# A change to a kernel

A Trainium2 kernel in raw Bass. Each change is traced through the code before it is run; then its result is given, and at the end why.

## The inputs

From the reference program:

~~~python
kernel_name = 'mk_vit_tower_cls_d2_tok_img512_r4_8ba7a3'
~~~

The reference program's inputs, by name, type and shape:

~~~text
x: float32 [64, 3, 224, 224]
cls_tok: float32 [1, 1, 128]
L0_tok_conv_w: float32 [128, 3, 16, 16]
L0_tok_conv_b: float32 [128]
L0_tok_cls_token: float32 [1, 1, 128]
L0_tok_pos_emb: float32 [1, 197, 128]
L0_tok_ln_f: float32 [128]
L0_tok_ln1_0: float32 [128]
L0_tok_qkv_0: float32 [384, 128]
L0_tok_wo_0: float32 [128, 128]
L0_tok_ln2_0: float32 [128]
L0_tok_gate_0: float32 [344, 128]
L0_tok_up_0: float32 [344, 128]
L0_tok_down_0: float32 [128, 344]
L0_tok_ln1_1: float32 [128]
L0_tok_qkv_1: float32 [384, 128]
L0_tok_wo_1: float32 [128, 128]
L0_tok_ln2_1: float32 [128]
L0_tok_gate_1: float32 [344, 128]
L0_tok_up_1: float32 [344, 128]
L0_tok_down_1: float32 [128, 344]
L0_attn_k_w1: float32 [128, 128]
L0_attn_k_b1: float32 [128]
L0_attn_k_w2: float32 [128, 64]
L0_attn_k_b2: float32 [64]
L0_attn_q_w1: float32 [128, 128]
L0_attn_q_b1: float32 [128]
L0_attn_q_w2: float32 [128, 64]
L0_attn_q_b2: float32 [64]
L0_attn_v_w: float32 [128, 128]
L0_attn_v_b: float32 [128]
L0_attn_ln_g: float32 [128]
L0_attn_ln_b: float32 [128]
L0_attn_o_w: float32 [128, 128]
L0_attn_o_b: float32 [128]
L0_ffn_Wr: float32 [128, 8]
L0_ffn_br: float32 [8]
L0_ffn_W1: float32 [8, 128, 512]
L0_ffn_b1: float32 [8, 512]
L0_ffn_W2: float32 [8, 512, 128]
L0_ffn_b2: float32 [8, 128]
L1_attn_tW: float32 [2, 128, 128]
L1_attn_tb: float32 [2, 128]
L1_attn_cW: float32 [2, 128, 128]
L1_attn_cb: float32 [2, 128]
L1_attn_aW: float32 [384]
L1_attn_ab: float32 [1]
L1_attn_frW: float32 [256, 128]
L1_attn_frb: float32 [128]
L1_attn_ffW: float32 [256, 128]
L1_attn_ffb: float32 [128]
L1_ffn_gate_w: float32 [4, 128]
L1_ffn_thr_w: float32 [1, 128]
L1_ffn_fc1_w: float32 [4, 128, 128]
L1_ffn_lora_A: float32 [4, 128, 16]
L1_ffn_lora_B: float32 [4, 16, 128]
L1_ffn_fc2_w: float32 [4, 128, 128]
~~~

## The kernel

This version passes the check below. Parts that the changes do not touch are left out, as marked.

~~~python
import concourse.bass as bass
from concourse import mybir
from contextlib import ExitStack
import numpy as np
P = 128
D = 128
HEADS, DH = 8, 16
PATCH, SIDE = 16, 14
NPATCH = SIDE * SIDE
T = NPATCH + 1
L = T + 1
IMGS = 2
# ... lines 13 to 24 left out
N = IMGS * L
BLK = 32
TINY = 2.0 ** 20
GH = HEADS // 2
HR = GH * DH
# ... lines 30 to 42 left out
CSPEC = [("ident", P), ("centre", D), ("mean", D), ("ones", D), ("hmask", 4), ("smask", 4), ("lowrows", 2), ("sel", P),
# ... lines 44 to 54 left out
def build(nc, iters, patches, weights, experts, consts, out):
# ... lines 56 to 59 left out
    with ctx:
# ... lines 61 to 67 left out
        def c(name, a=0, b=None, rows=P):
            o, n = CAT[name]
            return C[0:rows, o + a:o + (n if b is None else b)]
# ... lines 71 to 86 left out
        lnv = per_stream("lnv", [P, 2, N])
        rs = per_stream("rs", [P, 2, N])
        z = per_stream("z", [P, IMGS, L])
        h = [t[:].rearrange("p i t -> p (i t)")[:, 0:IMGS * T].rearrange("p (i t) -> p i t", i=IMGS) for t in z]
        ql = per_stream("ql", [HR + GH, 2, IMGS, T], f16)
        k1 = per_stream("k1", [P, 2, IMGS, T], f16)
        k2 = per_stream("k2", [HR + GH, 2, IMGS, T], f16)
# ... lines 94 to 103 left out
        IT = IMGS * T
        qmh = view(regA, 0, "h i t", half=True, h=HEADS, i=IMGS, t=T)
        qml = view(regA, HEADS * IT // 2, "h i t", half=True, h=HEADS, i=IMGS, t=T)
        xe = view(regA, 0, "e s n", half=True, e=NE, s=2, n=N)
        sil = view(regB, 0, "j n", j=3, n=IT)
        ff = view(regB, 3 * IT, "j n", j=3, n=IT)
        on = view(regB, 6 * IT, "g n", g=2, n=IT)
        mk = view(regB, 0, "e n", half=True, e=NE, n=N)
        zs = view(regB, NE * N // 2, "s n", half=True, s=2, n=N)
        pt = list(zip(view(regC, 0, "c a t", c=2, a=GH, t=T), view(regB, 2 * IT, "c a t", c=2, a=GH, t=T)))
        qh = view(regC, 2 * IT, "g i t", half=True, g=2, i=IMGS, t=T)
        kt = view(regC, 3 * IT, "g i t", half=True, g=2, i=IMGS, t=T)
        oS = view(regB, 0, "g n", g=2, n=IT)
# ... lines 117 to 122 left out
        zn = view(regA, 6 * N, "one n", one=1, n=N)
# ... lines 124 to 150 left out
        def bank(x, b, n=N, rows=P, a=0, row0=0):
            return ps[x][0][row0:row0 + rows, b, a:a + n]
        def banks(x, b, n, rows=P, a=0):
            return ps[x][0][0:rows, b:b + 2, a:a + n]
        class Signal:
            def __init__(self, name, times=1, by=1, blocks=False, split=False):
                self.sems = [ctx.enter_context(nc.semaphore(f"{name}{x if split else ''}"))
                             for x in range(STREAMS if split else 1)]
                self.times, self.by, self.blocks = times, by, blocks
            def of(self, x):
                return self.sems[x % len(self.sems)]
            def done(self, it, x, k=0):
                if len(self.sems) > 1:
                    return it * (self.times * self.by) + (k + 1) * self.by
                at = x * self.times + k if self.blocks else k * STREAMS + x
                return it * (self.times * STREAMS * self.by) + (at + 1) * self.by
# ... lines 167 to 170 left out
        img_loaded = Signal("img_loaded", 1, 16, split=True)
        emb_mm = Signal("emb_mm")
        emb_ready = Signal("emb_ready")
        img_used = Signal("img_used")
        STEPS = [(i, 2 * g + a) for g in range(2) for i in range(IMGS) for a in range(2)]
        GS = len(STEPS) // 2
        NMAX = 2 * len(STEPS)
# ... lines 178 to 208 stand in the diff
        ff_ready = Signal("ff_ready", 2 * 3)
        down_mm = Signal("down_mm", 2)
        cen_mm = Signal("cen_mm", 5)
        csq_ready = Signal("csq_ready", 5)
# ... lines 213 to 272 left out
        own = Signal("vector_own", CHAIN, split=True)
        EMB1 = 3
        LOADS = 16 * (-(-WTOT // PIECE) - (-CTOT // PIECE))
        XS = range(STREAMS)
# ... lines 277 to 308 left out
        def _(pool):
            with pool.Fori(0, iters) as it:
                for l in range(2):
                    for x in XS:
                        pool.wait_ge(qk_ready.of(x), qk_ready.done(it, x, 4 * l + 3))
                        k2f, ktf = (t[x][0:HR].rearrange("p g i t -> p (g i t)") for t in (k2, kt))
                        nc.gpsimd.tensor_tensor(k2f, ktf, c("ones", 0, 1, rows=HR).broadcast_to([HR, 2 * IT]),
                                                ALU.mult).then_inc(k2_ready.of(x), 1)
                for x in XS:
                    pool.wait_ge(z_ready.of(x), z_ready.done(it, x, 0))
                    nc.gpsimd.tensor_tensor(X[x][:], X[x][:], z[x][:], ALU.add).then_inc(Hz_ready.of(x), 1)
                for x in XS:
                    Xf = X[x][:].rearrange("p i t -> p (i t)")
                    for e in range(NE):
# ... lines 323 to 325 left out
                        nc.gpsimd.tensor_tensor(Xf, Xf, ysel[x][:, e], ALU.add).then_inc(Hy_ready.of(x), 1)
        @block.scalar
        def _(act):
            nc.scalar.preload_act_table_set(LNEXP)
            act.wait_ge(setup_d, 1)
            def rsqrt_of(it, x, k, src, eps, dims=(P, 1)):
                rows = dims[0]
                nc.scalar.activation(lnv[x][0:rows, 0, 0:src.shape[-1]], src, ACT.Ln, bias=eps).then_inc(ln_done.of(x), 1)
                act.wait_ge(ln_done.of(x), ln_done.done(it, x, k))
                nc.scalar.activation(rs[x][0:rows, 0, 0:src.shape[-1]], lnv[x][0:rows, 0, 0:src.shape[-1]],
                                     ACT.Exp, scale=-0.5).then_inc(rs_ready.of(x), 1)
            def rms(it, o, k):
                for x in XS:
                    act.wait_ge(x_ready.of(x), x_ready.done(it, x, o))
                    nc.scalar.activation(sq[x][:, 0:IMGS * T].rearrange("p (i t) -> p i t", i=IMGS),
                                         X[x][:, :, 1:L], ACT.Square).then_inc(sq_ready.of(x), 1)
                for x in XS:
                    act.wait_ge(ms_mm.of(x), ms_mm.done(it, x, o))
                    rsqrt_of(it, x, k, bank(x, 0, IMGS * T), 1e-6)
            def layernorm(it, o, k):
                for x in XS:
                    act.wait_ge(cen_mm.of(x), cen_mm.done(it, x, o))
                    nc.scalar.activation(sq[x][:, :], bank(x, 0), ACT.Square).then_inc(csq_ready.of(x), 1)
                for x in XS:
                    act.wait_ge(var_mm.of(x), var_mm.done(it, x, o))
                    rsqrt_of(it, x, k, bank(x, 1), 1e-5)
# ... lines 352 to 364 stand in the diff
                        act.wait_ge(v_mm.of(x), v_mm.done(it, x, l))
                        for cc, (_, m) in enumerate(TC):
                            last = nc.scalar.copy(va[x][0:m, :, cc, :, 0:DH],
                                                  bank(x, 3, 512, rows=m).rearrange("p (i c h d) -> p i c h d", i=IMGS, c=2, h=HEADS)[:, :, cc])
                        last.then_inc(v_ready.of(x), 1)
                    for g in range(2):
                        for x in XS:
                            act.wait_ge(nmT_mm.of(x), nmT_mm.done(it, x, 2 * l + g))
# ... lines 373 to 378 stand in the diff
                                    last = nc.scalar.activation(pt[x][s // 2 % 2][0:m, cc, 2 * (s % 2):2 * (s % 2) + 2].rearrange("p a t -> p (a t)"),
# ... lines 380 to 394 stand in the diff
                            act.wait_ge(gu_mm.of(x), gu_mm.done(it, x, 3 * l + j))
# ... lines 396 to 403 stand in the diff
                    nc.scalar.activation(gel[x][:, 0], bank(x, 2), ACT.Gelu, bias=w("k_b1"))
                    nc.scalar.activation(gel[x][:, 1], bank(x, 3), ACT.Gelu, bias=w("q_b1")).then_inc(gel_ready.of(x), 1)
                nc.scalar.preload_act_table_set(LNEXP)
                for x in XS:
                    act.wait_ge(kq2_mm.of(x), kq2_mm.done(it, x))
                    for s, b in enumerate(("k_b2", "q_b2")):
                        last = nc.scalar.activation(kq[x][:, s].rearrange("p i t -> p (i t)"), bank(x, 2 + s, rows=KD),
                                                    ACT.Identity, bias=w(b, rows=KD))
                    last.then_inc(kq_ready.of(x), 1)
# ... lines 413 to 425 stand in the diff
                for x in XS:
                    act.wait_ge(ohT_mm.of(x), ohT_mm.done(it, x))
                    nc.scalar.copy(ohT[x][:], bank(x, 3, rows=2 * NE))
                    nc.scalar.mul(ohTs[x][:], bank(x, 3, rows=2 * NE), SC).then_inc(ohT_ready.of(x), 1)
                for e in range(NE):
                    for x in XS:
                        act.wait_ge(mk_mm.of(x), mk_mm.done(it, x, e))
                        nc.scalar.copy(mk[x][:, e], bank(x, 2 + e % 2)).then_inc(mk_ready.of(x), 1)
                for x in XS:
# ... lines 435 to 441 stand in the diff
                        act.wait_ge(tc_mm.of(x), tc_mm.done(it, x, i))
                        if i:
                            act.wait_ge(xh_ready.of(x), xh_ready.done(it, x, 0))
# ... lines 445 to 447 left out
                for x in XS:
                    act.wait_ge(xT_mm.of(x), xT_mm.done(it, x))
                    for cc, (_, m) in enumerate(LC):
                        last = nc.scalar.copy(xTS[x][0:m, :, cc],
                                              bank(x, 2, 512, rows=m).rearrange("p (i c d) -> p i c d", i=IMGS, c=2)[:, :, cc])
                    last.then_inc(xT_ready.of(x), 1)
                for x in XS:
                    act.wait_ge(am_ready.of(x), am_ready.done(it, x))
                    for i in range(IMGS):
                        for cc, (_, m) in enumerate(LC):
                            last = nc.scalar.activation(aS[x][0:m, i, cc], aS[x][0:m, i, cc], ACT.Exp,
# ... lines 459 to 461 left out
                for x in XS:
                    act.wait_ge(pT_mm.of(x), pT_mm.done(it, x))
                    for cc, (_, m) in enumerate(LC):
                        last = nc.scalar.copy(pTS[x][0:m, :, cc], banks(x, 0, L, rows=m, a=cc * L))
                    last.then_inc(pT_ready.of(x), 1)
                for x in XS:
                    act.wait_ge(att_mm.of(x), att_mm.done(it, x))
                    nc.scalar.copy(att[x], bank(x, 3)).then_inc(att_ready.of(x), 1)
                nc.scalar.preload_act_table(ACT.Sigmoid)
                for x in XS:
                    act.wait_ge(gate_mm.of(x), gate_mm.done(it, x))
# ... lines 473 to 479 stand in the diff
                    for e in range(E2):
                        act.wait_ge(h2_mm.of(x), h2_mm.done(it, x, e))
                        nc.scalar.activation(hid[x][:, e], bank(x, e % 2), ACT.Relu).then_inc(h2_ready.of(x), 1)
                for x in XS:
                    act.wait_ge(wr_mm.of(x), wr_mm.done(it, x))
                    nc.scalar.copy(wr[x], bank(x, 2, rows=E2 * R2)).then_inc(wr_ready.of(x), 1)
        @block.vector
        def _(dve):
# ... lines 488 to 491 left out
            for x in XS:
                V.memset(va[x][:], 1.0)
                V.memset(k2[x][HR:], 1.0)
            V.tensor_scalar(w1row[:], c("ones", 0, 1).broadcast_to([P, L]), w("aw", 0, 1), None, ALU.mult)
            V.tensor_scalar(owg[:], w("o_w"), w("ln_g"), None, ALU.mult)
            for l in range(2):
                V.tensor_scalar(w(f"qkv{l}", 0, 2 * D), w(f"qkv{l}", 0, 2 * D), w(f"ln1_{l}"), DH ** -0.5, ALU.mult, ALU.mult)
                V.tensor_scalar(w(f"qkv{l}", 2 * D), w(f"qkv{l}", 2 * D), w(f"ln1_{l}"), None, ALU.mult)
                V.tensor_scalar(w(f"gate{l}"), w(f"gate{l}"), w(f"ln2_{l}"), None, ALU.mult)
                V.tensor_scalar(w(f"up{l}"), w(f"up{l}"), w(f"ln2_{l}"), None, ALU.mult)
            V.tensor_scalar(w("pos", 1), w("pos", 1), w("conv_b"), None, ALU.add)
            V.tensor_scalar(w("pos", 0, 1), w("pos", 0, 1), w("cls_token"), None, ALU.add)
            for k, (reg, _) in enumerate(EXPERT_PIECES):
                dst, a = (W1s, W2s)[k // 2], (k % 2) * PIECE
                dve.wait_ge(stage_loaded, 16 * len(EXPERT_PIECES))
                V.tensor_scalar(dst[:, 0, a:a + PIECE], reg[:, 0:PIECE], SC, None, ALU.mult)
            V.tensor_scalar(b1s[:], w("b1", rows=2 * NE), SC, None, ALU.mult)
            V.tensor_scalar(b2s[:], w("b2", rows=2 * NE), SC, None, ALU.mult)
            for name in ("b1", "b2"):
                last = V.tensor_scalar(w(name, rows=2 * NE), w(name, rows=2 * NE), SC, None, ALU.mult)
            last.then_inc(setup_d, 1)
            dve.wait_ge(setup_d, 1)
            for k, (reg, _) in enumerate(EXPERT_PIECES):
                dst, a = (W1s, W2s)[k // 2], (k % 2) * PIECE
                V.scalar_tensor_tensor(dst[:, 1, a:a + PIECE], reg[:, 0:PIECE], SC, dst[:, 0, a:a + PIECE],
                                       ALU.mult, ALU.subtract)
            V.scalar_tensor_tensor(b1s[:], b1s[:], c("lowrows", 1, 2, rows=2 * NE), w("b1", rows=2 * NE), ALU.mult, ALU.add)
            V.scalar_tensor_tensor(b2s[:], b2s[:], c("lowrows", 1, 2, rows=2 * NE), w("b2", rows=2 * NE), ALU.mult, ALU.add)
# ... lines 520 to 522 left out
            V.tensor_scalar(obp[:], bank(0, 0, 1), w("o_b"), None, ALU.add)
            V.tensor_copy(G[:], bank(0, 1, D, rows=E2 * R2)).then_inc(setup_d, 1)
            def embed(it, x):
                dve.wait_ge(emb_mm.of(x), emb_mm.done(it, x))
                V.tensor_tensor(img[x][:, 0].rearrange("p (i t) -> p i t", i=IMGS),
                                bank(x, 3, IMGS * NPATCH).rearrange("p (i t) -> p i t", i=IMGS),
                                w("pos", 1).unsqueeze(1).broadcast_to([P, IMGS, NPATCH]), ALU.add).then_inc(emb_ready.of(x), 1)
            for x in XS:
                embed(0, x)
            with dve.Fori(0, iters) as it:
# ... lines 533 to 537 left out
                def scale_h(o, k):
                    for x in XS:
                        dve.wait_ge(rs_ready.of(x), rs_ready.done(it, x, k))
                        V.tensor_tensor(h[x], X[x][:, :, 1:L],
                                        rs[x][:, 0, 0:IMGS * T].rearrange("p (i t) -> p i t", i=IMGS),
                                        ALU.mult).then_inc(h_ready.of(x), 1)
                def add_x(x, b, sig, k, r, at=1):
                    dve.wait_ge(sig.of(x), sig.done(it, x, k))
                    V.tensor_tensor(X[x][:, :, at:L], X[x][:, :, at:L],
                                    bank(x, b, IMGS * (L - at)).rearrange("p (i t) -> p i t", i=IMGS),
                                    ALU.add).then_inc(r[0].of(x), 1)
                def scale_z(o, k, dst):
                    for x in XS:
                        dve.wait_ge(rs_ready.of(x), rs_ready.done(it, x, k))
                        V.tensor_tensor(dst[x][:].rearrange("p i t -> p (i t)") if dst is z else dst[x][:],
                                        bank(x, 0), rs[x][:, 0], ALU.mult).then_inc(z_ready.of(x), 1)
                for x in XS:
                    dve.wait_ge(emb_ready.of(x), emb_ready.done(it, x))
# ... lines 556 to 606 stand in the diff
                            V.tensor_tensor(ff[x][0:m, j], sil[x][0:m, j], bank(x, (2 * j + 1) % 4, IMGS * T, rows=m),
                                            ALU.mult).then_inc(ff_ready.of(x), 1)
# ... lines 609 to 620 stand in the diff
                        src = bank(x, 0, 512, rows=m).rearrange("p (i c d) -> p i c d", i=IMGS, c=2)
                        last = V.tensor_tensor(vS[x][0:m, :, cc], src[:, :, cc],
                                               w("v_b", rows=m).unsqueeze(1).broadcast_to([m, IMGS, D]), ALU.add)
                    last.then_inc(v0_ready.of(x), 1)
                for x in XS:
                    dve.wait_ge(kq_ready.of(x), kq_ready.done(it, x))
                    kqf = kq[x].rearrange("p s i t -> p s (i t)")
                    V.tensor_tensor(kqs[x], kqf, kqf, ALU.mult).then_inc(kqs_ready.of(x), 1)
                for x in XS:
# ... lines 630 to 636 stand in the diff
                    dve.wait_ge(sc_mm.of(x), sc_mm.done(it, x))
                    for a, n, m in ((0, L, P), (L, LC[1][1], LC[1][1])):
# ... lines 639 to 651 stand in the diff
                    def flat(k):
                        return g[:, k].rearrange("p c e -> p (c e)")
                    def spread(k):
                        return lgs[x][:, k].unsqueeze(2).broadcast_to([TK, NTK, NE])
                    then(x, V.tensor_tensor(flat(0), bank(x, 2, NTK * NE, rows=TK), w("br", rows=TK), ALU.add))
                    then(x, V.tensor_reduce(lgs[x][:, 0], g[:, 0], AX.X, ALU.max))
                    then(x, V.tensor_tensor(g[:, 1], g[:, 0], spread(0), ALU.is_ge))
                    then(x, V.tensor_tensor(flat(2), flat(1), c("iota", rows=TK), ALU.mult))
# ... lines 660 to 667 left out
                for e in range(NE):
                    for x in XS:
                        dve.wait_ge(mk_ready.of(x), mk_ready.done(it, x, e))
                        V.tensor_tensor(xe[x][:, e], zs[x], mk[x][:, e].unsqueeze(1).broadcast_to([P, 2, N]), ALU.mult).then_inc(xe_ready.of(x), 1)
# ... lines 672 to 675 left out
                for x in XS:
                    for e in range(NE):
                        dve.wait_ge(y_mm.of(x), y_mm.done(it, x, e))
                        V.scalar_tensor_tensor(ysel[x][:, e], bank(x, e % 4), SC ** -2, mk[x][:, e], ALU.mult, ALU.mult).then_inc(ysel_ready.of(x), 1)
                for x in XS:
                    Xf = X[x][:].rearrange("p i t -> p (i t)")
# ... lines 682 to 688 stand in the diff
                        dve.wait_ge(tc_ready.of(x), tc_ready.done(it, x, i))
                        then(x, V.tensor_tensor(dS[x], tS[x], src, ALU.subtract))
                        then(x, V.tensor_tensor(dS[x], dS[x], cS[x], ALU.mult))
                        V.tensor_tensor(xh[x][:, i].rearrange("p i t -> p (i t)"), dS[x], src, ALU.add).then_inc(xh_ready.of(x), 1)
                for x in XS:
                    dve.wait_ge(xh_ready.of(x), xh_ready.done(it, x, 1))
                    V.tensor_scalar(xw[x], xh[x][:, 1], w("aw", 2, 3), w("aw", 1, 2), ALU.mult, ALU.add).then_inc(xw_ready.of(x), 1)
                for x in XS:
                    dve.wait_ge(pair_mm.of(x), pair_mm.done(it, x))
                    for cc, (_, m) in enumerate(LC):
                        last = V.tensor_scalar(aS[x][0:m, :, cc], banks(x, 0, L, rows=m, a=cc * L), w("ab", rows=m), 0.0, ALU.add, ALU.max)
# ... lines 700 to 703 left out
                for x in XS:
# ... lines 705 to 708 left out
                    for cc, (_, m) in enumerate(LC):
                        last = V.tensor_tensor(aS[x][0:m, :, cc], aS[x][0:m, :, cc],
                                               am[x][0:m, 2, :, cc].unsqueeze(2).broadcast_to([m, IMGS, L]), ALU.mult)
                    last.then_inc(p_ready.of(x), 1)
                for x in XS:
                    dve.wait_ge(gate_ready.of(x), gate_ready.done(it, x))
                    zf = z[x][:].rearrange("p i t -> p (i t)")
                    Xf = X[x][:].rearrange("p i t -> p (i t)")
                    V.tensor_tensor(cS[x], cS[x], zf, ALU.mult)
# ... lines 718 to 724 stand in the diff
                    dve.wait_ge(gl_mm.of(x), gl_mm.done(it, x))
                    g, s = gl[x], gs[x]
                    lo = bank(x, 2, NTK * (E2 + 1), rows=TK).rearrange("p (c e) -> p c e", c=NTK)
                    def over(k, n=E2):
                        return s[:, k].unsqueeze(2).broadcast_to([TK, NTK, n])
                    V.tensor_scalar(g[:, 0, :, E2:], lo[:, :, E2:], -1.0, None, ALU.mult)
# ... lines 731 to 733 left out
                    V.tensor_reduce(s[:, 1], g[:, 1, :, 0:E2], AX.X, ALU.add)
                    then(x, V.tensor_scalar(s[:, 2], g[:, 1, :, E2], 1.0, None, ALU.add))
                    then(x, V.reciprocal(s[:, 3:5], s[:, 1:3]))
                    then(x, V.tensor_tensor(g[:, 2, :, 0:E2], g[:, 1, :, 0:E2], over(3), ALU.mult))
                    then(x, V.scalar_tensor_tensor(g[:, 2, :, 0:E2], over(4), -1.0 / E2, g[:, 2, :, 0:E2], ALU.mult, ALU.add))
                    then(x, V.tensor_scalar(g[:, 3, :, 0:E2], g[:, 2, :, 0:E2], 0.0, None, ALU.max))
                    then(x, V.tensor_reduce(s[:, 5], g[:, 3, :, 0:E2], AX.X, ALU.add))
                    then(x, V.scalar_tensor_tensor(s[:, 6], s[:, 5], 0.0, s[:, 5], ALU.is_equal, ALU.add))
                    then(x, V.reciprocal(s[:, 7], s[:, 6]))
                    V.tensor_tensor(wrep[x][:], g[:, 3, :, 0:E2].unsqueeze(3).broadcast_to([TK, NTK, E2, R2]),
                                    s[:, 7].unsqueeze(2).unsqueeze(3).broadcast_to([TK, NTK, E2, R2]),
                                    ALU.mult).then_inc(wv_ready.of(x), 1)
                for x in XS:
                    dve.wait_ge(wr_ready.of(x), wr_ready.done(it, x))
                    dve.wait_ge(lo_mm.of(x), lo_mm.done(it, x))
                    V.tensor_tensor(low[x], wr[x], bank(x, 3, rows=E2 * R2), ALU.mult).then_inc(low_ready.of(x), 1)
                for x in XS:
                    dve.wait_ge(ro_mm.of(x), ro_mm.done(it, x))
                    V.tensor_tensor(outS[x], X[x][:].rearrange("p i t -> p (i t)"), bank(x, 0), ALU.add).then_inc(out_ready.of(x), 1)
# ... lines 753 to 755 left out
        def _(pe):
# ... lines 757 to 776 left out
            with pe.Fori(0, iters) as it:
                def wait(x, sig, k=0):
                    pe.wait_ge(sig.of(x), sig.done(it, x, k))
                def unit(x, b, lhsT, rhs, sig=None, rows=P, n=N):
                    r = mm(bank(x, b, n, rows=rows), lhsT, rhs, start=True, stop=True)
                    if sig is not None:
                        r.then_inc(sig.of(x), 1)
                def mean_square(o):
                    for x in XS:
                        wait(x, sq_ready, o)
                        unit(x, 0, c("mean"), sq[x][:, 0:IMGS * T], ms_mm, n=IMGS * T)
                def layernorm(o, src, sig, k):
                    for x in XS:
                        wait(x, sig, k)
                        unit(x, 0, c("centre"), src(x), cen_mm)
                    for x in XS:
                        wait(x, csq_ready, o)
                        unit(x, 1, c("mean"), sq[x][:], var_mm)
                for l in range(2):
                    mean_square(2 * l)
                    for k, b in enumerate((1, 2, 3, 0)):
                        for x in XS:
                            if k == 0:
                                wait(x, h_ready, 2 * l)
                            unit(x, b, w(f"qkv{l}", D * k, D * k + D), flat(h[x]), qk_mm, n=IT)
# ... lines 802 to 807 left out
                    def row_scores(x, s, b, cc):
                        (i, hp), (t0, m) = STEPS[s], TC[cc]
                        for a in range(2):
                            last = mm(bank(x, b, T, rows=m, a=a * T), qmh[x][:, 2 * hp + a, i, t0:t0 + m], k1[x][:, hp // 2, i],
                                      start=True, stop=True)
                        return last
# ... lines 814 to 820 stand in the diff
                    def as_rows(x, g):
                        wait(x, max_ready, NMAX * l + (NMAX // 2 - 1 if g == 0 else NMAX - 1))
                        for i in range(IMGS):
                            for tc, (t0, m) in enumerate(TC):
                                last = mm(bank(x, 3 * g, m, rows=GH, a=i * T + t0, row0=HR), nm[x][0:m, i, tc, GH * g:GH * g + GH],
                                          identb[0:m, 0:m], start=True, stop=True, tile_position=(0, HR))
                        last.then_inc(nmT_mm.of(x), 1)
                    for n in range(NMAX // 2):
# ... lines 829 to 838 stand in the diff
                        as_rows(x, 0)
                    for x in XS:
                        second_maxima(x, 0, 0)
                    def scores(x, s):
# ... lines 843 to 850 stand in the diff
                            mm(bank(x, cc, 2 * T, rows=ms), k1[x][:, hp // 2, i, s0:s0 + ms], qmh[x][:, 2 * hp:2 * hp + 2, i],
                               start=True, stop=False)
                            last = mm(bank(x, cc, 2 * T, rows=ms), k2[x][:, hp // 2, i, s0:s0 + ms],
                                      qml[x][0:HR + GH, 2 * hp:2 * hp + 2, i], start=False, stop=True)
                        last.then_inc(score_mm.of(x), 1)
                    def values(x, s):
                        i, g = STEPS[s][0], STEPS[s][1] // 2
                        wait(x, exp_ready, 8 * l + s)
                        for cc, (_, m) in enumerate(TC):
# ... lines 860 to 866 stand in the diff
                        for s in range(GS * g, GS * g + GS):
                            end = s == GS * g + GS - 1
                            scores(1, s)
                            if g == 0 and s:
# ... lines 871 to 882 left out
                                second_maxima(1, s, 1)
                            if end:
                                values(0, s)
                                if g == 0:
# ... lines 887 to 899 stand in the diff
                    mean_square(2 * l + 1)
                    for j, (f0, m) in enumerate(FCH):
                        for x in XS:
# ... lines 903 to 907 left out
                            unit(x, b, w(f"gate{l}", f0, f0 + m), flat(h[x]), None, m, IMGS * T)
                            unit(x, b + 1, w(f"up{l}", f0, f0 + m), flat(h[x]), gu_mm, m, IMGS * T)
# ... lines 910 to 916 left out
                layernorm(0, lambda x: flat(X[x][:]), x_ready, 5)
                for x in XS:
                    wait(x, z_ready, 0)
                    unit(x, 2, w("k_w1"), flat(z[x][:]))
                    unit(x, 3, w("q_w1"), flat(z[x][:]), kq1_mm)
# ... lines 922 to 926 left out
                for x in XS:
                    wait(x, gel_ready)
                    unit(x, 2, w("k_w2"), gel[x][:, 0], rows=KD)
                    unit(x, 3, w("q_w2"), gel[x][:, 1], kq2_mm, rows=KD)
                for x in XS:
                    wait(x, kqs_ready)
                    wait(x, v0_ready)
                    for s in range(2):
                        unit(x, s, c("ones", rows=KD), kqs[x][:, s], nn_mm if s else None)
# ... lines 936 to 949 left out
                layernorm(1, lambda x: rS[x], r_ready, 0)
                for x in XS:
                    wait(x, z_ready, 1)
                    unit(x, 2, owg[:], zn[x], ao_mm)
                layernorm(2, lambda x: flat(X[x][:]), H_ready, 0)
# ... lines 955 to 966 left out
                for e in range(NE):
                    for x in XS:
# ... lines 969 to 972 left out
                        unit(x, 2 + e % 2, expselb[:, e], ohT[x][0:NE], mk_mm)
# ... lines 974 to 985 left out
                for x in XS:
                    for e in range(NE):
                        if e >= 4:
                            wait(x, ysel_ready, e - 4)
                        for j in range(NJ):
# ... lines 991 to 993 left out
                            for ws, hp in ((0, 0), (0, 1), (1, 0)):
                                last = mm(bank(x, e % 4), W2s[:, ws, o:o + D], hs[x][:, j, hp],
                                          start=(j == 0 and ws == 0 and hp == 0), stop=(j == NJ - 1 and ws == 1))
                        last.then_inc(y_mm.of(x), 1)
                    wait(x, ysel_ready, 4)
                    unit(x, 0, b2s[:], ohTs[x][:], y_mm)
                layernorm(3, lambda x: flat(X[x][:]), H_ready, 1)
                for i in range(2):
                    for x in XS:
                        wait(x, z_ready if i == 0 else xh_ready, 3 if i == 0 else 0)
                        src = flat(z[x][:]) if i == 0 else flat(xh[x][:, 0])
                        unit(x, 2 - 2 * i, w("tW", D * i, D * i + D), src)
                        unit(x, 3 - 2 * i, w("cW", D * i, D * i + D), src, tc_mm)
# ... lines 1007 to 1044 left out
                for x in XS:
                    wait(x, H_ready, 2)
                    unit(x, 0, c("centre"), flat(X[x][:]), cen_mm)
                embed(it + 1, 1, range(EMB1))
                for x in XS:
                    wait(x, csq_ready, 4)
                    unit(x, 1, c("mean"), sq[x][:], var_mm)
                embed(it + 1, 1, range(EMB1, KP))
                for x in XS:
# ... lines 1054 to 1058 left out
                    for e in range(E2):
                        if e >= 2:
                            wait(x, h2_ready, e - 2)
                        unit(x, e % 2, w("fc1", D * e, D * e + D), zf, h2_mm)
# ... lines 1063 to 1074 left out
                for x in XS:
                    wait(x, low_ready)
                    unit(x, 0, G[:], low[x], ro_mm)
def arrange(inp):
# ... lines 1079 to 1093 left out
    for l in range(2):
        qkv = g[f"L0_tok_qkv_{l}"].T
        put(f"qkv{l}", np.concatenate([qkv[:, HR * k:HR * k + HR] for k in range(4) for _ in range(2)] + [qkv[:, 2 * D:]], axis=1))
# ... lines 1097 to 1149 left out
    k["hmask"] = np.tile(np.repeat(np.eye(GH), DH, axis=0), (2, 1))
    k["smask"] = np.zeros((P, GH))
    k["smask"][0:HR] = k["hmask"][0:HR]
    k["smask"][HR:HR + GH] = np.eye(GH)
    k["lowrows"] = np.zeros((P, 2))
    k["lowrows"][HR:, 0] = -1.0
    k["lowrows"][NE:2 * NE, 1] = -1.0
    sel = np.zeros((P, P))
    for q in range(4):
        sel[BLK * q + DH, BLK * q:BLK * q + BLK] = 1.0
    k["sel"] = sel
# ... lines 1161 to 1185 left out
~~~

## The check

Each version is built for the chip and then run in the instruction-level simulator with its race detector on. The run must end, and the outputs must be finite and agree with the reference within bounds. A version can fail by a data race, a semaphore race, a deadlock, NaN or inf, wrong values, a read of memory that it has not written, or a refusal by the build. The simulator fills memory that was never written with NaN and refuses most reads of bytes that still belong to an earlier tile.

## Change 1, to the kernel above

~~~diff
--- before.py
+++ after.py
@@ -178,31 +178,33 @@
         x_ready = Signal("x_ready", 1 + 4 + 1)
         sq_ready = Signal("sq_ready", 5)
         ms_mm = Signal("ms_mm", 5)
-        ln_done = Signal("ln_done", 5 + 2 + 5 + 1)
-        rs_ready = Signal("rs_ready", 5 + 2 + 5 + 1)
+        ln_done = Signal("ln_done", 5 + 5 + 1)
+        rs_ready = Signal("rs_ready", 5 + 5 + 1)
         h_ready = Signal("h_ready", 4)
         qk_mm = Signal("qk_mm", 2 * 4)
         v_mm = Signal("v_mm", 2)
         qk_ready = Signal("qk_ready", 2 * 4)
-        k1_ready = Signal("k1_ready", 2)
+        k1_ready = Signal("k1_ready", 2 * 2)
         k2_ready = Signal("k2_ready", 2)
         nmT_mm = Signal("nmT_mm", 2 * 2)
         nmT_ready = Signal("nmT_ready", 2 * 2)
-        qml_ready = Signal("qml_ready", 2 * 2)
+        qml_ready = Signal("qml_ready", 2 * 4)
         stage_loaded = ctx.enter_context(nc.semaphore("experts_loaded"))
         zh_ready = Signal("zh_ready")
         hh_ready = Signal("hh_ready", NJ, blocks=True)
         v_ready = Signal("v_ready", 2)
         qm_ready = Signal("qm_ready", 2)
-        qm1_ready = Signal("qm1_ready", 2)
+        qm1_ready = Signal("qm1_ready", 2 * 2)
         max_mm = Signal("max_mm", 2 * NMAX)
         max_ready = Signal("max_ready", 2 * NMAX)
         score_mm = Signal("score_mm", 2 * 8)
         exp_ready = Signal("exp_ready", 2 * 8)
-        pv_mm = Signal("pv_mm", 2)
-        o_ready = Signal("o_ready", 2)
-        sum_mm = Signal("sum_mm", 2)
-        on_ready = Signal("on_ready", 2)
+        pv_mm = Signal("pv_mm", 2 * 2)
+        o_ready = Signal("o_ready", 2 * 2)
+        sum_mm = Signal("sum_mm", 2 * 2)
+        lsum_ready = Signal("lsum_ready", 2 * 2, split=True)
+        rsum_ready = Signal("rsum_ready", 2 * 2, split=True)
+        on_ready = Signal("on_ready", 2 * 2, split=True)
         wo_mm = Signal("wo_mm", 2)
         gu_mm = Signal("gu_mm", 2 * 3)
         sil_ready = Signal("sil_ready", 2 * 3)
@@ -352,13 +354,17 @@
             with act.Fori(0, iters) as it:
                 nc.scalar.preload_act_table_set(LNEXP)
                 for l in range(2):
-                    rms(it, 2 * l, 3 * l)
+                    rms(it, 2 * l, 2 * l)
                     for k, (dst, g, b) in enumerate(((qh, 0, 1), (qh, 1, 2), (kt, 0, 3), (kt, 1, 0))):
                         for x in XS:
                             act.wait_ge(qk_mm.of(x), qk_mm.done(it, x, 4 * l + k))
                             nc.scalar.copy(dst[x][:, g].rearrange("p i t -> p (i t)"), bank(x, b, IT)).then_inc(qk_ready.of(x), 1)
                     for x in XS:
                         act.wait_ge(qk_ready.of(x), qk_ready.done(it, x, 4 * l + 3))
+                        for a in range(2, GH):
+                            last = nc.scalar.activation(qmh[x][:, a], qh[x][:, 0], ACT.Copy, scale=c("hmask", a, a + 1))
+                        last.then_inc(qm1_ready.of(x), 1)
+                    for x in XS:
                         for a in range(GH):
                             last = nc.scalar.activation(qmh[x][:, GH + a], qh[x][:, 1], ACT.Copy, scale=c("hmask", a, a + 1))
                         last.then_inc(qm1_ready.of(x), 1)
@@ -373,6 +379,10 @@
                             nc.scalar.copy(ql[x][HR:HR + GH, g].rearrange("p i t -> p (i t)"),
                                            bank(x, 3 * g, IT, rows=GH, row0=HR)).then_inc(nmT_ready.of(x), 1)
                         for s in range(GS * g, GS * g + GS):
+                            if s == GS + 1:
+                                for x in XS:
+                                    act.wait_ge(pv_mm.of(x), pv_mm.done(it, x, 2 * l))
+                                    nc.scalar.copy(oS[x][:, 0], bank(x, 2, IT)).then_inc(o_ready.of(x), 1)
                             for x in XS:
                                 act.wait_ge(score_mm.of(x), score_mm.done(it, x, 8 * l + s))
                                 for cc, (_, m) in enumerate(TC):
@@ -380,15 +390,17 @@
                                                                 bank(x, cc, 2 * T, rows=m), ACT.Exp)
                                 last.then_inc(exp_ready.of(x), 1)
                     for x in XS:
-                        act.wait_ge(pv_mm.of(x), pv_mm.done(it, x, l))
-                        nc.scalar.copy(oS[x], banks(x, 2, IMGS * T)).then_inc(o_ready.of(x), 1)
-                    for x in XS:
-                        act.wait_ge(sum_mm.of(x), sum_mm.done(it, x, l))
-                        nc.scalar.activation(lnv[x][:, :, 0:IMGS * T], banks(x, 0, IMGS * T), ACT.Ln).then_inc(ln_done.of(x), 1)
-                        act.wait_ge(ln_done.of(x), ln_done.done(it, x, 3 * l + 1))
-                        nc.scalar.activation(rs[x][:, :, 0:IMGS * T], lnv[x][:, :, 0:IMGS * T], ACT.Exp,
-                                             scale=-1.0).then_inc(rs_ready.of(x), 1)
-                    rms(it, 2 * l + 1, 3 * l + 2)
+                        act.wait_ge(pv_mm.of(x), pv_mm.done(it, x, 2 * l + 1))
+                        nc.scalar.copy(oS[x][:, 1], bank(x, 3, IT)).then_inc(o_ready.of(x), 1)
+                    for x in XS:
+                        for g in range(2):
+                            act.wait_ge(sum_mm.of(x), sum_mm.done(it, x, 2 * l + g))
+                            nc.scalar.activation(lnv[x][:, g, 0:IT], bank(x, g, IT), ACT.Ln).then_inc(lsum_ready.of(x), 1)
+                        for g in range(2):
+                            act.wait_ge(lsum_ready.of(x), lsum_ready.done(it, x, 2 * l + g))
+                            nc.scalar.activation(rs[x][:, g, 0:IT], lnv[x][:, g, 0:IT], ACT.Exp,
+                                                 scale=-1.0).then_inc(rsum_ready.of(x), 1)
+                    rms(it, 2 * l + 1, 2 * l + 1)
                     nc.scalar.preload_act_table(ACT.Silu)
                     for j, (_, m) in enumerate(FCH):
                         for x in XS:
@@ -396,8 +408,8 @@
                             nc.scalar.activation(sil[x][0:m, j], bank(x, (2 * j) % 4, IMGS * T, rows=m),
                                                  ACT.Silu).then_inc(sil_ready.of(x), 1)
                     nc.scalar.preload_act_table_set(LNEXP)
-                rms(it, 4, 6)
-                layernorm(it, 0, 7)
+                rms(it, 4, 4)
+                layernorm(it, 0, 5)
                 nc.scalar.preload_act_table(ACT.Gelu)
                 for x in XS:
                     act.wait_ge(kq1_mm.of(x), kq1_mm.done(it, x))
@@ -413,13 +425,13 @@
                 for x in XS:
                     act.wait_ge(nmax_ready.of(x), nmax_ready.done(it, x))
                     nc.scalar.activation(lnv[x][0:KD], kqs[x], ACT.Ln, scale=TINY).then_inc(ln_done.of(x), 1)
-                    act.wait_ge(ln_done.of(x), ln_done.done(it, x, 8))
+                    act.wait_ge(ln_done.of(x), ln_done.done(it, x, 6))
                     nc.scalar.activation(rs[x][0:KD], lnv[x][0:KD], ACT.Exp, scale=-0.5).then_inc(rs_ready.of(x), 1)
                 for x in XS:
                     act.wait_ge(r_mm.of(x), r_mm.done(it, x))
                     nc.scalar.copy(rS[x], bank(x, 0)).then_inc(r_ready.of(x), 1)
-                layernorm(it, 1, 9)
-                layernorm(it, 2, 10)
+                layernorm(it, 1, 7)
+                layernorm(it, 2, 8)
                 for x in XS:
                     act.wait_ge(z_ready.of(x), z_ready.done(it, x, 2))
                     nc.scalar.copy(zs[x][:, 0], z[x][:].rearrange("p i t -> p (i t)")).then_inc(zh_ready.of(x), 1)
@@ -435,7 +447,7 @@
                     for j in range(NJ):
                         act.wait_ge(hid_mm.of(x), hid_mm.done(it, x, j))
                         nc.scalar.activation(hs[x][:, j, 0], bank(x, j), ACT.Relu).then_inc(hh_ready.of(x), 1)
-                layernorm(it, 3, 11)
+                layernorm(it, 3, 9)
                 nc.scalar.preload_act_table(ACT.Sigmoid)
                 for i in range(2):
                     for x in XS:
@@ -473,7 +485,7 @@
                     nc.scalar.activation(tS[x], bank(x, 2), ACT.Sigmoid, bias=w("ffb"))
                     nc.scalar.activation(cS[x], bank(x, 0), ACT.Sigmoid, bias=w("frb")).then_inc(gate_ready.of(x), 1)
                 nc.scalar.preload_act_table_set(LNEXP)
-                layernorm(it, 4, 12)
+                layernorm(it, 4, 10)
                 for x in XS:
                     act.wait_ge(gd_ready.of(x), gd_ready.done(it, x))
                     nc.scalar.activation(gl[x][:, 1], gl[x][:, 0], ACT.Exp).then_inc(ge_ready.of(x), 1)
@@ -556,51 +568,52 @@
                     V.tensor_copy(X[x][:, :, 2:L], img[x][:, 0].rearrange("p (i t) -> p i t", i=IMGS)).then_inc(img_used.of(x), 1)
                     V.tensor_copy(X[x][:, :, 1:2], w("pos", 0, 1).unsqueeze(1).broadcast_to([P, IMGS, 1])).then_inc(x_ready.of(x), 1)
                 for l in range(2):
-                    scale_h(2 * l, 3 * l)
+                    scale_h(2 * l, 2 * l)
                     for g in range(2):
                         for x in XS:
                             dve.wait_ge(qk_ready.of(x), qk_ready.done(it, x, 4 * l + g))
                             qlg, qhg = (t[x][0:HR, g].rearrange("p i t -> p (i t)") for t in (ql, qh))
                             V.tensor_tensor(qlg, bank(x, 1 + g, IT, rows=HR), qhg, ALU.subtract)
                             if g == 0:
-                                for a in range(GH):
+                                for a in range(2):
                                     last = V.tensor_scalar(qmh[x][:, a], qh[x][:, 0], c("hmask", a, a + 1), None, ALU.mult)
                                 last.then_inc(qm_ready.of(x), 1)
                     for g in range(2):
                         for x in XS:
                             dve.wait_ge(qk_ready.of(x), qk_ready.done(it, x, 4 * l + 2 + g))
                             k1g, ktg = (t[x][:, g].rearrange("p i t -> p (i t)") for t in (k1, kt))
-                            last = V.scalar_tensor_tensor(k1g, ktg, c("lowrows", 0, 1), bank(x, 3 - 3 * g, IT), ALU.mult, ALU.add)
-                            if g:
-                                last.then_inc(k1_ready.of(x), 1)
+                            V.scalar_tensor_tensor(k1g, ktg, c("lowrows", 0, 1), bank(x, 3 - 3 * g, IT),
+                                                   ALU.mult, ALU.add).then_inc(k1_ready.of(x), 1)
                     def maxima(x, s, b, cc):
                         (i, hp), m = STEPS[s], TC[cc][1]
                         return V.tensor_reduce(nm[x][0:m, i, cc, 2 * hp:2 * hp + 2],
                                                bank(x, b, 2 * T, rows=m).rearrange("p (a t) -> p a t", a=2),
                                                AX.X, ALU.max, negate=True)
-                    def masked_low(x, g):
-                        dve.wait_ge(nmT_ready.of(x), nmT_ready.done(it, x, 2 * l + g))
-                        for a in range(GH):
-                            last = V.tensor_scalar(qml[x][0:HR + GH, GH * g + a], ql[x][:, g],
-                                                   c("smask", a, a + 1, rows=HR + GH), None, ALU.mult)
-                        last.then_inc(qml_ready.of(x), 1)
+                    def masked_low(g):
+                        for pair in range(2):
+                            for x in XS:
+                                if pair == 0:
+                                    dve.wait_ge(nmT_ready.of(x), nmT_ready.done(it, x, 2 * l + g))
+                                for a in (2 * pair, 2 * pair + 1):
+                                    last = V.tensor_scalar(qml[x][0:HR + GH, GH * g + a], ql[x][:, g],
+                                                           c("smask", a, a + 1, rows=HR + GH), None, ALU.mult)
+                                last.then_inc(qml_ready.of(x), 1)
                     for n in range(NMAX):
                         if n == NMAX // 2 + 1:
-                            for x in XS:
-                                masked_low(x, 0)
+                            masked_low(0)
                         for x in XS:
                             dve.wait_ge(max_mm.of(x), max_mm.done(it, x, NMAX * l + n))
-                            maxima(x, n // 2, n % 3 if n < NMAX // 2 else 3, n % 2).then_inc(max_ready.of(x), 1)
-                    for x in XS:
-                        masked_low(x, 1)
+                            maxima(x, n // 2, (n + 1) % 3 if n < NMAX // 2 else 3, n % 2).then_inc(max_ready.of(x), 1)
+                    masked_low(1)
                     if l == 0:
                         dve.wait_ge(stored, it * (16 * STREAMS) + 16 * STREAMS)
                     for x in XS:
-                        dve.wait_ge(rs_ready.of(x), rs_ready.done(it, x, 3 * l + 1))
-                        V.tensor_tensor(on[x], oS[x], rs[x][:, :, 0:IMGS * T], ALU.mult).then_inc(on_ready.of(x), 1)
+                        for g in range(2):
+                            dve.wait_ge(rsum_ready.of(x), rsum_ready.done(it, x, 2 * l + g))
+                            V.tensor_tensor(on[x][:, g], oS[x][:, g], rs[x][:, g, 0:IT], ALU.mult).then_inc(on_ready.of(x), 1)
                     for x in XS:
                         add_x(x, 2, wo_mm, l, (x_ready,))
-                    scale_h(2 * l + 1, 3 * l + 2)
+                    scale_h(2 * l + 1, 2 * l + 1)
                     for j, (_, m) in enumerate(FCH):
                         for x in XS:
                             dve.wait_ge(sil_ready.of(x), sil_ready.done(it, x, 3 * l + j))
@@ -609,12 +622,12 @@
                     for x in XS:
                         add_x(x, 2, down_mm, l, (x_ready,))
                 for x in XS:
-                    dve.wait_ge(rs_ready.of(x), rs_ready.done(it, x, 6))
+                    dve.wait_ge(rs_ready.of(x), rs_ready.done(it, x, 4))
                     V.scalar_tensor_tensor(X[x][:, :, 1:L], X[x][:, :, 1:L], w("ln_f"),
                                            rs[x][:, 0, 0:IMGS * T].rearrange("p (i t) -> p i t", i=IMGS),
                                            ALU.mult, ALU.mult)
                     V.tensor_copy(X[x][:, :, 0:1], w("cls_tok").unsqueeze(1).broadcast_to([P, IMGS, 1])).then_inc(x_ready.of(x), 1)
-                scale_z(0, 7, z)
+                scale_z(0, 5, z)
                 for x in XS:
                     dve.wait_ge(v0_mm.of(x), v0_mm.done(it, x))
                     for cc, (_, m) in enumerate(LC):
@@ -630,7 +643,7 @@
                     dve.wait_ge(nn_mm.of(x), nn_mm.done(it, x))
                     V.tensor_scalar(kqs[x], banks(x, 0, N, rows=KD), 1e-24, None, ALU.max).then_inc(nmax_ready.of(x), 1)
                 for x in XS:
-                    dve.wait_ge(rs_ready.of(x), rs_ready.done(it, x, 8))
+                    dve.wait_ge(rs_ready.of(x), rs_ready.done(it, x, 6))
                     kqf = kq[x].rearrange("p s i t -> p s (i t)")
                     V.scalar_tensor_tensor(kqf, kqf, TINY ** 0.5, rs[x][0:KD], ALU.mult, ALU.mult).then_inc(kqn_ready.of(x), 1)
                 for x in XS:
@@ -639,13 +652,13 @@
                         last = V.tensor_tensor(As[x][0:m, :, a:a + n], banks(x, 2, n, rows=m, a=a),
                                                c("causal", a, a + n, rows=m).unsqueeze(1).broadcast_to([m, IMGS, n]), ALU.mult)
                     last.then_inc(As_ready.of(x), 1)
-                scale_z(1, 9, zn)
+                scale_z(1, 7, zn)
                 for x in XS:
                     dve.wait_ge(ao_mm.of(x), ao_mm.done(it, x))
                     dve.wait_ge(Hz_ready.of(x), Hz_ready.done(it, x))
                     Xf = X[x][:].rearrange("p i t -> p (i t)")
                     V.scalar_tensor_tensor(Xf, bank(x, 2), obp[:], Xf, ALU.add, ALU.add).then_inc(H_ready.of(x), 1)
-                scale_z(2, 10, z)
+                scale_z(2, 8, z)
                 for x in XS:
                     dve.wait_ge(rt_mm.of(x), rt_mm.done(it, x))
                     g = lg[x]
@@ -682,7 +695,7 @@
                     dve.wait_ge(y_mm.of(x), y_mm.done(it, x, NE))
                     dve.wait_ge(Hy_ready.of(x), Hy_ready.done(it, x, NE - 1))
                     V.scalar_tensor_tensor(Xf, bank(x, 0), SC ** -2, Xf, ALU.mult, ALU.add).then_inc(H_ready.of(x), 1)
-                scale_z(3, 11, z)
+                scale_z(3, 9, z)
                 for i in range(2):
                     for x in XS:
                         src = (z[x][:] if i == 0 else xh[x][:, 0]).rearrange("p i t -> p (i t)")
@@ -718,7 +731,7 @@
                     then(x, V.tensor_tensor(tS[x], tS[x], tS[x], ALU.mult))
                     then(x, V.tensor_tensor(tS[x], tS[x], cS[x], ALU.add))
                     V.tensor_tensor(Xf, Xf, tS[x], ALU.add).then_inc(H_ready.of(x), 1)
-                scale_z(4, 12, z)
+                scale_z(4, 10, z)
                 for x in XS:
                     embed(it + 1, x)
                 for x in XS:
@@ -814,7 +827,7 @@
                     def second_maxima(x, s, cc):
                         n = NMAX // 2 + 2 * s + cc
                         if s == 0 and cc == 0:
-                            wait(x, qm1_ready, l)
+                            wait(x, qm1_ready, 2 * l + 1)
                             wait(x, v_ready, l)
                         wait(x, max_ready, NMAX * l + n - 1)
                         row_scores(x, GS + s, 3, cc).then_inc(max_mm.of(x), 1)
@@ -829,10 +842,13 @@
                         for x in XS:
                             if n == 0:
                                 wait(x, qm_ready, l)
-                                wait(x, k1_ready, l)
+                                wait(x, k1_ready, 2 * l)
+                            elif n == 2:
+                                wait(x, qm1_ready, 2 * l)
+                                wait(x, k1_ready, 2 * l + 1)
                             elif n >= 3:
                                 wait(x, max_ready, NMAX * l + n - 3)
-                            row_scores(x, n // 2, n % 3, n % 2).then_inc(max_mm.of(x), 1)
+                            row_scores(x, n // 2, (n + 1) % 3, n % 2).then_inc(max_mm.of(x), 1)
                             if n == 2:
                                 values_in(x)
                     for x in XS:
@@ -843,8 +859,8 @@
                         i, hp = STEPS[s]
                         if s == 0:
                             wait(x, k2_ready, l)
-                        if s % GS == 0:
-                            wait(x, qml_ready, 2 * l + s // GS)
+                        if s % GS < 2:
+                            wait(x, qml_ready, 4 * l + hp)
                         if s:
                             wait(x, exp_ready, 8 * l + s - 1)
                         for cc, (s0, ms) in enumerate(TC):
@@ -860,7 +876,7 @@
                             for a in range(GH):
                                 last = mm(bank(x, 2 + g, T, rows=BLK, a=i * T, row0=BLK * a), va[x][0:m, i, cc, GH * g + a],
                                           pt[x][s // 2 % 2][0:m, cc, a], start=(cc == 0), stop=(cc == 1), tile_position=(0, BLK * a))
-                        if s == len(STEPS) - 1:
+                        if s % GS == GS - 1:
                             last.then_inc(pv_mm.of(x), 1)
                     for g in range(2):
                         scores(0, GS * g)
@@ -887,13 +903,15 @@
                                     for x in XS:
                                         as_rows(x, 1)
                                 values(1, s)
-                    for x in XS:
-                        wait(x, o_ready, l)
+                    for g in range(2):
+                        for x in XS:
+                            if g == 0:
+                                wait(x, exp_ready, 8 * l + 7)
+                            wait(x, o_ready, 2 * l + g)
+                            unit(x, g, c("sel"), oS[x][:, g], sum_mm, n=IMGS * T)
+                    for x in XS:
                         for g in range(2):
-                            unit(x, g, c("sel"), oS[x][:, g], sum_mm if g else None, n=IMGS * T)
-                    for x in XS:
-                        wait(x, on_ready, l)
-                        for g in range(2):
+                            wait(x, on_ready, 2 * l + g)
                             last = mm(bank(x, 2, IMGS * T), w(f"wo{l}", D * g, D * g + D), on[x][:, g],
                                       start=(g == 0), stop=(g == 1))
                         last.then_inc(wo_mm.of(x), 1)
~~~

### Trace

1. The diff, hunk by hunk.
   - Signals: `ln_done` and `rs_ready` go from 13 to 11 per trip. `k1_ready`, `qm1_ready`, `pv_mm`, `o_ready`, `sum_mm` and `on_ready` go to 4, and `qml_ready` to 8. `lsum_ready` and `rsum_ready` are new. They and `on_ready` are split per stream.
   - ACT head: heads 2 and 3 of `qmh` now come from ACT, with their own `qm1_ready` increment.
   - ACT exp loop: at `s == GS + 1`, bank 2 is copied to `oS[:,0]`.
   - ACT tail: bank 3 goes to `oS[:,1]`, then Ln and Exp run per group.
   - ACT and DVE elsewhere: rms, layernorm and `scale_z` indices are renumbered.
   - DVE: heads 0 and 1 only, `k1_ready` per group, `masked_low(g)` by pair, maxima bank `(n + 1) % 3`, `on` per group.
   - PE: waits at n = 0 and n = 2, bank `(n + 1) % 3`, `qml_ready` for `s % GS < 2`, `pv_mm` at s = 3 and 7, sums per group, `on_ready` per group.

2. Shared signals without `blocks=True` use `at = k * STREAMS + x`, so each of their producers should increment k-major, x-minor.
   - `qm1_ready`: one x loop for k = 2l, then another for 2l+1. `k1_ready`: g outer, x inner. `qml_ready`: g, pair, x, so k = 4l+2g+pair.
   - `o_ready`: an x loop at s = 5, then an x loop after the steps. `sum_mm`: g outer, x inner.
   - `pv_mm`: `values(0, s)` and `values(1, s)` both stand under `if end:`, giving (0,3), (1,3), (0,7), (1,7).
   - Every order matches its formula. `on_ready`, `lsum_ready` and `rsum_ready` are produced x outer, g inner, which does not match the shared formula, but they are split, with `done = it*4 + k + 1`. Closed.

3. Renumbering. Production order on ACT is rms 0 to 3 in the layers, rms 4, layernorm 5, the kq norm 6, then layernorms 7, 8, 9, 10: eleven in all. Consumers: `scale_h(2 * l, 2 * l)`, `scale_h(2 * l + 1, 2 * l + 1)`, wait 4, `scale_z(0, 5, z)`, wait 6, then `scale_z` 7, 8, 9, 10. They agree one for one.

4. Who writes `qmh` before `row_scores` reads it? With GS = 4, steps 0 to 3 have hp 0, 1, 0, 1. So n = 0, 1 read heads 0, 1 and n = 2, 3 read heads 2, 3.
   - n = 0 waits `qm_ready` (DVE heads 0, 1); n = 2 waits `wait(x, qm1_ready, 2 * l)` (ACT heads 2, 3). n = 4 to 7 repeat those heads for image 1.
   - Second half: hp 2, 3 need heads 4 to 7, and `wait(x, qm1_ready, 2 * l + 1)` covers them.
   - The ACT source `qh[:,0]` precedes `qk_ready` 4l+3, which ACT waits on. In the second ACT loop the wait is gone, but the first loop's x = 1 wait is the larger count. Closed.
   - The old `qmh` bytes: PE's earlier reads precede its `qk_mm`, which ACT has met. Earlier DVE uses of regA precede `h_ready`, which those matmuls wait for.

5. Banks under the rotated maxima. Projections sit in banks 1, 2, 3, 0 for k = 0 to 3.
   - n = 0 writes bank 1 and n = 1 bank 2. DVE reads them in the `ql` subtractions, all ahead of the g = 0 `k1` instruction in the queue. The Trainium skill's PSUM page gives that engine's queue as strict FIFO, and a DVE instruction reached its `k1_ready` increment only after the earlier ones. ACT's copies of those banks fed `qk_ready`, on which DVE waited. So `k1_ready` 2l frees both; n = 1 needs no wait of its own.
   - n = 2 writes bank 0, read by the g = 1 `k1` instruction. `wait(x, k1_ready, 2 * l + 1)` frees it.
   - n = 3 writes bank 1 and waits max n-3 = 0, which used bank 1. n = 7 writes bank 2 and waits max 4, also bank 2. DVE uses the same `(n + 1) % 3`.
   - `as_rows(x, 0)` writes bank 0 after max 7, which covers the reads of banks 0, 1, 2 by n = 5, 6, 7. `values_in` after n = 2 is left out, but bank 3's `k1` reader is already awaited.

6. Does `k1` group 1 arrive before second-half scores read `k1[:, 1]`? PE waited 2l+1 at n = 2. Yes.

7. `qml`: s = 0, 1 wait 4l+0 and 4l+1; s = 4, 5 have hp 2, 3 and wait 4l+2 and 4l+3. Pair p writes heads 4g+2p and 4g+2p+1, exactly `2 * hp` and `2 * hp + 1`. Steps 2, 3, 6, 7 reuse them. `masked_low` waits on `nmT_ready` for both streams in pair 0, and pair 1 follows.

8. Could ACT's early copy deadlock? At s = 5 ACT waits `pv_mm` 2l for both streams. `values(1, 3)` is issued before `scores(0, 4)` opens g = 1, and needs exp step 3, which ACT has done. DVE's `masked_low(0)` at n = 9 waits for both `as_rows(x, 0)`, issued before any second maxima; `masked_low(1)` needs nmT of g = 1, which ACT copies after exp step 3. No cycle in the printed lines. Lines 871 to 882 are left out.

9. Bank 2 during that copy: after step 3, PE writes scores to banks 0, 1 and values to `2 + g` = 3. Bank 2 is next written by the `wo` matmul, after `on_ready`. The Trainium skill's PSUM page counts collisions by bank × quadrant, and the banks differ. Both images are complete at s = 3, since image 0 came in s = 0, 1.

10. Does the early `oS[:,0]` write hit live bytes? It is regB 0 to IT; `pt[1]` is regB 2·IT to 6·IT (8T = 4·IT words), and `on` starts at 6·IT. `sil` and `mk` share it, but their readers precede the current projections. Lines 117 to 122 may hold other views and cannot be judged.

11. Sum tail. PE g = 0 writes bank 0 after `exp_ready` 8l+7 and `o_ready` 2l; g = 1 writes bank 1, with that exp wait already met and `o_ready` 2l+1 giving its operand. Without the exp wait, bank 0 could collide with the last Exp, since `o_ready` 2l comes at step 5; the new line supplies it. ACT then reads bank g after `sum_mm` 2l+g. All four sums need nothing from Ln, so ACT's waits on `sum_mm` cannot block in the x-outer order.

12. `lnv` and `rs`: each Exp waits on its own Ln through `lsum_ready`. DVE multiplies after `rsum_ready`, which follows `o_ready` through `sum_mm`, so `oS` is complete. The later rms overwrite of `rs[:,0]` comes after `on_ready`, `wo_mm` and `x_ready`. The `stored` wait still precedes `on`.

13. Accumulation: `wo` waits on `on_ready` between its two matmuls, and no other group starts in that stream's bank 2 meanwhile. New operands are one-bank ACT reads and `[P,1]` scales, both legal. Five more semaphores are used; the total cannot be formed.

14. Nothing found fails. The riskiest new access is the sum into banks 0 and 1 after the early `o_ready`, closed by `wait(x, exp_ready, 8 * l + 7)`; next is n = 2 into bank 0, closed by `wait(x, k1_ready, 2 * l + 1)`. The forecast is a pass, with the left-out lines as the residual doubt.

Verdict before the run: it passes the check (chance of passing: 88 in 100).

### Result

The version passed the check.

## Why change 1 passed

A near version deadlocked:

~~~text
DeadlockException: Deadlock detected!
simulate(): machine quiescent with 26 timeline(s) still parked — deadlock:
  core 0 I-1281: parked on SemWait { wait: SyncWait { sync_type: semaphore, id: 137, ant_name: Some("rsum_ready"), wait_mode: sem_ge_reg, wait_value: None, wait_reg: Some("DVE_tmp_1259") }, receive_overhead_ns: 7 }
  core 0 I-134: parked on SemWait { wait: SyncWait { sync_type: semaphore, id: 117, ant_name: Some("qk_ready"), wait_mode: sem_ge_reg, wait_value: None, wait_reg: Some("Pool_tmp_131") }, receive_overhead_ns: 35 }
[cut]
~~~

From that version to this one:

~~~diff
--- before.py
+++ after.py
@@ -203,7 +203,7 @@
         o_ready = Signal("o_ready", 2 * 2)
         sum_mm = Signal("sum_mm", 2 * 2)
-        lsum_ready = Signal("lsum_ready", 2 * 2)
-        rsum_ready = Signal("rsum_ready", 2 * 2)
-        on_ready = Signal("on_ready", 2 * 2)
+        lsum_ready = Signal("lsum_ready", 2 * 2, split=True)
+        rsum_ready = Signal("rsum_ready", 2 * 2, split=True)
+        on_ready = Signal("on_ready", 2 * 2, split=True)
         wo_mm = Signal("wo_mm", 2)
         gu_mm = Signal("gu_mm", 2 * 3)
~~~

The weak place is the ACT tail. Its loop runs `for x in XS` outside and `for g in range(2)` inside, while an unsplit `Signal` without `blocks=True` counts `at = k * STREAMS + x`, group first. The left-out value of `STREAMS` is taken as 2, as `scores(0, ...)` and `scores(1, ...)` indicate.

Without `split=True`, in the first layer and trip, stream 0's two Ln instructions raise `lsum_ready` to 2. The first Exp waits for 1. The second waits for `done(0, 0, 1)` = 3, and the third increment is stream 1's Ln, which stands behind that wait on the same queue. ACT blocks itself. `rsum_ready` stays at 1, while DVE's second wait needs 3.

The message prints a park on `rsum_ready` against a DVE register, which fits. ACT's own park is likely in the cut part. Pool's `qk_ready` park is likely a consequence, since ACT no longer produces those increments.

`split=True` gives each stream its own semaphore and makes `done` equal `it * 4 + k + 1`. The waits are then for 1 and 2, which that stream's own two increments meet. `on_ready`, produced in the same order, is split too; leaving only it unsplit was not run. The deciding rule comes from the code: a wait must not count on an increment that stands behind it on the same queue, as happens here when the count in `done` does not match the order of the increments.

On a chip. No chip run of this version is shown, and a pass in the simulator leaves that open.

The trace in hindsight. The forecast was right. Step 2 decided it: it names the x-outer, g-inner order of `lsum_ready`, `rsum_ready` and `on_ready` and closes it with `split=True`.

Step 11 is false in "Without the exp wait, bank 0 could collide with the last Exp". `values(0, 7)` and `values(1, 7)` precede the sums on PE, and each has already executed `wait(x, exp_ready, 8 * l + s)`, with s = 7. The new exp wait is redundant. Step 14 is therefore false in "closed by `wait(x, exp_ready, 8 * l + 7)`".

Steps 8 and 10 rested partly on left-out lines; the pass settles both for the simulator.

To carry over. When a signal shared by several streams gets more steps per trip, compare the loop order of its increments with the order that its count formula assumes, and look for a wait whose missing increment stands later on the same queue. Where the orders differ, check that each stream has its own semaphore.
